# A change to a kernel

A Trainium2 kernel in raw Bass. Each change is traced through the code before it is run; then its result is given, and at the end why.

## The inputs

The reference program's inputs, by name, type and shape:

~~~text
x: float32 [8, 256, 128]
ctx_512: float32 [8, 64, 64]
g_xattn: float32 [1]
g_ffn: float32 [1]
L0_xattn_Wk: float32 [128, 128]
L0_xattn_bk: float32 [128]
L0_xattn_Wq: float32 [128, 128]
L0_xattn_bq: float32 [128]
L0_xattn_Wv: float32 [128, 128]
L0_xattn_bv: float32 [128]
L0_xattn_Wck: float32 [64, 128]
L0_xattn_bck: float32 [128]
L0_xattn_Wcq: float32 [128, 128]
L0_xattn_bcq: float32 [128]
L0_xattn_Wcv: float32 [64, 128]
L0_xattn_bcv: float32 [128]
L0_xattn_Wp: float32 [128, 128]
L0_xattn_bp: float32 [128]
L0_ffn_Wr: float32 [128, 8]
L0_ffn_br: float32 [8]
L0_ffn_ln_g: float32 [128]
L0_ffn_ln_b: float32 [128]
L0_ffn_W1: float32 [8, 128, 512]
L0_ffn_b1: float32 [8, 512]
L0_ffn_W2: float32 [8, 512, 128]
L0_ffn_b2: float32 [8, 128]
~~~

## The kernel

This version passes the check below. Parts that the changes do not touch are left out, as marked.

~~~python
from contextlib import ExitStack
import concourse.bass as bass
from concourse import mybir
ALU = mybir.AluOpType
ACT = mybir.ActivationFunctionType
AX_X = mybir.AxisListType.X
F32 = mybir.dt.float32
BF16 = mybir.dt.bfloat16
I32 = mybir.dt.int32
U32 = mybir.dt.uint32
P = 128
B = 8
T = 256
# ... lines 14 to 19 left out
E = 8
# ... lines 21 to 25 left out
R = 2 * D
# ... lines 27 to 39 left out
NRT = 16
def build(nc, a, out):
    nchunk = 4
    CT = 4
    with ExitStack() as ctx:
# ... lines 45 to 52 left out
        ps_all = ctx.enter_context(nc.psum_tensor("ps_all", [P, 8 * 512], F32))
        def pb(i, n=1):
            return ps_all[:, 512 * i:512 * (i + n)]
# ... lines 56 to 73 left out
        before = sb("before", [P, P], BF16)
# ... lines 75 to 151 left out
        fill = sb("fill", [P, E])
        fill_i = sb("fill_i", [P, E], I32)
        pos = sb("pos", [P, 2, E])
# ... lines 155 to 167 left out
        at = [0]
# ... lines 169 to 178 left out
        s_stand_sp = sem("sp_wait_stands_alone")
# ... lines 180 to 208 left out
        s_pw = [sem(f"pieces_written_{c}") for c in range(4)]
# ... lines 210 to 214 left out
        s_ldq = sem("queries_loaded")
        s_ldk = sem("keys_loaded")
        s_ones = sem("ones_made")
        s_kone = [sem("shift_rows_of_first_keys_written"), sem("shift_rows_of_keys_written")]
        s_s = sem("scores_ready")
        s_red = sem("scores_reduced")
# ... lines 221 to 223 left out
        s_n2 = sem("shift2_done")
        s_mw = sem("shift_written")
        s_mr = sem("shift_rows_loaded")
        s_stt = sem("scoresT_ready")
# ... lines 228 to 235 left out
        s_yn = sem("heads_normalised")
        s_y = sem("y_summed")
        s_yt = sem("y_transposed")
        s_yts = sem("yT_copied")
        s_xb = sem("x_plus_bias")
        s_att = sem("attention_projected")
        s_x1 = sem("x1_done")
# ... lines 243 to 249 left out
        s_zTp = sem("z_transposed")
        s_zT = sem("zT_copied")
        s_lgp = sem("logits_projected")
        s_lg = sem("logits_done")
        s_xn = sem("expert_input_done")
        s_rt = sem("routing_step")
        s_ge = sem("gate_exp_done")
        s_rkp = sem("ranks_counted")
# ... lines 258 to 268 left out
        s_hTc = sem("hidden_activated")
        s_yp = sem("expert_output_projected")
        s_yc = sem("expert_output_biased")
# ... lines 272 to 282 stand in the diff
                   (rpack[:], a["rpack"].partition_broadcast(P)),
                   (ctx_sb[:], a["ctx"].rearrange("(t p) c -> p t c", p=P))]
        NLD = 3
# ... lines 286 to 291 left out
        def _(sp):
            for c in range(nchunk):
# ... lines 294 to 299 left out
            for ty in range(2):
                sp.dma_start(q_scr[:, ty, SHIFT:QROWS, :].rearrange("b r t -> r b t"),
                             zrows[0:R].unsqueeze(1).to_broadcast([R, B, NP * T])).then_inc(s_init, 16)
# ... lines 303 to 309 left out
            def write_pieces(c):
                for j in range(3):
                    sp.wait_ge(s_p3, 3 * c + j + 1)
                    for bb in range(2):
                        b = 2 * c + bb
                        dst = k_scr[b] if j == 1 else q_scr[b, j // 2, 0:SHIFT]
                        sp.dma_start(dst.rearrange("(i r) (n t) -> (r n) i t", i=3, n=NP),
                                     piece[c % 2][:, j, :, bb * T:(bb + 1) * T]).then_inc(s_pw[c], 16)
            def load(b):
                if not isinstance(b, int) or b >= 1:
                    sp.wait_ge(s_ldq, 16 * NLD * b)
                    sp.sem_inc(s_stand_sp, 1)
                    sp.wait_ge(s_ldk, 32 * NLD * b)
                    sp.sem_inc(s_stand_sp, 1)
                for run in KRUNS:
                    for h in range(2):
                        sp.dma_start(K[run[0] + h:run[0] + run[2]:2, bass.ds(b % RING, 1), h, :, :]
                                     .rearrange("r o n t -> r (o n t)"),
                                     k_scr[bass.ds(b, 1), run[1] + h:run[1] + run[2]:2].rearrange("o r t -> r (o t)")
                                     ).then_inc(s_ldk, 16)
                for run in QRUNS:
                    sp.dma_start(QQ[run[0]:run[0] + run[2], bass.ds(b % RING, 1)].rearrange("r o y n t -> r (o y) (n t)"),
                                 q_scr[bass.ds(b, 1), :, run[1]:run[1] + run[2], :]
                                 .rearrange("o y r t -> r (o y) t")).then_inc(s_ldq, 16)
            def shifts(hf, b, half):
                sp.wait_ge(s_n2, hf + 1)
                sp.sem_inc(s_stand_sp, 1)
                sp.dma_start(m_scr[bass.ds(hf, 1)].rearrange("o i r q -> r (o i) q"), shift[:]).then_inc(s_mw, 16)
                sp.wait_ge(s_mw, 16 * (hf + 1))
                sp.sem_inc(s_stand_sp, 1)
                sp.dma_start(QQ[SHIFT:SHIFT + 2 * NS, bass.ds(b % RING, 1), :, 4 * half:4 * half + 4, :]
                             .rearrange("i o y n t -> i (o y) (n t)"),
                             m_scr[bass.ds(hf, 1)].rearrange("o i (h y r) q -> (o i h) y (r q)", h=2, y=2)
                             ).then_inc(s_mr, 16)
                sp.wait_ge(s_mr, 16 * (hf + 1))
                sp.sem_inc(s_stand_sp, 1)
            def shift_rows(slots, done):
                for h in range(2):
                    sp.dma_start(K[SHIFT + h:SHIFT + 2 * NS:2, slots, h, :, :].rearrange("r s n t -> r s (n t)"),
                                 orows[0:NS].unsqueeze(1).to_broadcast([NS, slots.stop - slots.start, NP * T])
# ... lines 350 to 352 left out
            shift_rows(slice(0, 1), s_kone[0])
# ... lines 354 to 356 left out
            sp.wait_ge(s_pw[0], 16 * 6)
            load(0)
            load_context_keys()
            write_pieces(1)
            write_pieces(2)
# ... lines 362 to 389 stand in the diff
            sp.wait_ge(s_stt, 8 * B)
            sp.dma_start(kflat[:, 0:E * (F + C)], a["bpack"].partition_broadcast(P)).then_inc(s_eb, 16)
            dead_slots(sp, range(E // 2))
            def load_block(j, v):
                if not isinstance(j, int) or j >= U:
                    sp.wait_ge(s_yc, 2 * (j - U) + 2)
                    sp.sem_inc(s_stand_sp, 1)
# ... lines 397 to 405 left out
            with sp.Fori(1, NBLK // U) as i:
# ... lines 407 to 411 left out
        def _(pool):
# ... lines 413 to 419 left out
            pool.affine_select(out=ident[:], in_=ident[:], compare_op=ALU.not_equal, fill=1.0, base=0,
                               pattern=[[-1, P]], channel_multiplier=1).then_inc(s_cst, 1)
            pool.affine_select(out=causal[:], in_=causal[:], compare_op=ALU.is_ge, fill=NEG, base=0,
                               pattern=[[-1, P]], channel_multiplier=1).then_inc(s_cst, 1)
            pool.affine_select(out=before[:], in_=before[:], compare_op=ALU.is_gt, fill=0.0, base=0,
# ... lines 425 to 436 left out
            for c in range(nchunk):
                if c == 0:
                    pool.memset(flat[:, 0:NP * T // 2], 0.0).then_inc(s_zero, 1)
# ... lines 440 to 446 left out
                for j in range(3):
                    last = 0 if j == 1 else 2
                    pool.wait_ge(s_p2b, 3 * c + j + 1)
                    if j == 0 and c >= 2:
                        pool.wait_ge(s_pw[c - 2], 16 * 6)
# ... lines 452 to 475 left out
            def v_blocks(hf, b, half):
                if not isinstance(hf, int) or hf >= 2:
                    pool.wait_ge(s_pv, hf - 1)
                    pool.sem_inc(s_stand_pool, 1)
# ... lines 480 to 482 left out
            def select(b, k):
                pool.wait_ge(s_exp, 8 * b + k + 1)
                pool.sem_inc(s_stand_pool, 1)
# ... lines 486 to 488 left out
            def y_sum(hf, half):
                pool.wait_ge(s_yn, hf + 1)
                if half == 0 and (not isinstance(hf, int) or hf >= 2):
                    pool.wait_ge(s_yt, bass_half(hf))
                pool.tensor_tensor(y_sb[:, :, 64 * half:64 * half + 64], yn[:, 0], yn[:, 1], ALU.add).then_inc(s_y, 1)
            def bass_half(hf):
                return hf // 2
            def ffn_norm(b):
# ... lines 497 to 500 left out
                if not isinstance(b, int) or b >= 1:
# ... lines 502 to 506 left out
                pool.tensor_tensor(rs[:, 1, :], rs[:, 1, :], eps2[:], ALU.add).then_inc(s_zr, 1)
                pool.wait_ge(s_zr, n0 + 4)
                pool.tensor_tensor(rs[:, 1, :], rs[:, 1, :], half_neg[:, 0:2], ALU.pow).then_inc(s_zr, 1)
            def record(b):
                pool.wait_ge(s_xn, 2 * b + 2)
                pool.sem_inc(s_stand_pool, 1)
                pool.tensor_copy(rcd[:, buf(b), :, C:2 * C], x_sb[:, bass.ds(2 * b, 2), :]).then_inc(s_xc, 1)
            def scatter(b):
                pool.wait_ge(s_xc, b + 1)
                pool.sem_inc(s_stand_pool, 1)
                pool.wait_ge(s_rt, NRT * b + NRT)
                pool.sem_inc(s_stand_pool, 1)
                for t in range(2):
                    pool.indirect_dma_start(out=xs_scr, out_offset=bass.IndirectOffsetOnAxis(
                        ap=slot[:, buf(b), t:t + 1].bitcast(U32), axis=0), in_=rcd[:, buf(b), t, :], in_offset=None
                        ).then_inc(s_sc[buf(b)], 16)
            def body(b, prev3, prev2, prev, cur):
                for k in range(NP):
                    if prev3 and k == 2:
                        record(b - 3)
                    if prev3 and k == 4:
                        scatter(b - 3)
                    if cur:
                        if k == 0:
                            v_blocks(2 * b, b, 0)
# ... lines 532 to 541 stand in the diff
                        if k == 4:
                            if not isinstance(b, int) or b >= 2:
                                pool.wait_ge(s_x1, b - 1)
                            pool.sem_inc(s_stand_pool, 1)
                            pool.tensor_tensor(
                                xb[:], x_sb[:, bass.ds(2 * b - 2, 2), :],
                                att_bias[:].unsqueeze(1).to_broadcast([P, 2, C]), ALU.add).then_inc(s_xb, 1)
            pool.wait_ge(s_zero, 10)
            pool.wait_ge(s_v, nchunk)
            pool.wait_ge(s_vc, 2)
            body(0, False, False, False, True)
            pool.wait_ge(s_abias, 1)
            body(1, False, False, True, True)
            body(2, False, True, True, True)
            with pool.Fori(3, B) as b:
                body(b, True, True, True, True)
            body(B, True, True, True, False)
            body(B + 1, True, True, False, False)
            body(B + 2, True, False, False, False)
            def write_out(j, v):
                pool.wait_ge(s_yc, 2 * j + 2)
                pool.sem_inc(s_stand_pool, 1)
                pool.indirect_dma_start(out=out, out_offset=bass.IndirectOffsetOnAxis(
                    ap=yg[v][:, C:C + 1].bitcast(U32), axis=0), in_=yg[v][:, 0:C], in_offset=None,
                    bounds_check=B * T - 1, oob_is_err=False).then_inc(s_yw[v], 16)
            with pool.Fori(0, NBLK // U) as i:
# ... lines 568 to 574 left out
        def _(act):
# ... lines 576 to 588 left out
            for c in range(nchunk):
                if c >= 2:
                    act.wait_ge(s_pw[c - 2], 16 * 6)
                for j in range(3):
# ... lines 593 to 600 left out
                    if j == 1 and c < nchunk - 1:
# ... lines 602 to 608 left out
            def exp(b, k):
                act.wait_ge(s_stt, 8 * b + k + 1)
                if not isinstance(b, int) or b >= 1:
                    act.wait_ge(s_pv, 2 * b - 1 + k // 4)
                act.activation(probs[:, k, :], pb(2 + 2 * (k % 2), 2), ACT.Exp).then_inc(s_exp, 1)
            def vc_blocks(hf, b, half):
                if not isinstance(hf, int) or hf >= 2:
# ... lines 616 to 622 left out
            def shift1(hf):
                act.wait_ge(s_mt, hf + 1)
                if not isinstance(hf, int) or hf >= 1:
                    act.wait_ge(s_mw, 16 * hf)
                act.activation(shift[:, 0, :], pb(7)[0:32, 0:P], ACT.Copy, scale=-1.0).then_inc(s_n1, 1)
            def o_copy(hf):
                act.wait_ge(s_pv, hf + 1)
                if not isinstance(hf, int) or hf >= 1:
                    act.wait_ge(s_ot, hf)
                act.copy(o_sb[:], pb(6)).then_inc(s_osb, 1)
            def yT_copy(b):
                act.wait_ge(s_yt, b + 1)
                act.copy(yT[:], pb(7)[:, 0:T]).then_inc(s_yts, 1)
# ... lines 636 to 642 stand in the diff
                            vc_blocks(2 * b, b, 0)
# ... lines 644 to 661 stand in the diff
                        xn_norm(b - 2)
            def xn_norm(b):
                act.wait_ge(s_zr, 5 * b + 5)
                if isinstance(b, int) and b == B - 1:
                    act.wait_ge(s_sc[0], 32 * (b - 1))
                elif not isinstance(b, int) or 1 <= b < B - 2:
# ... lines 668 to 671 left out
            def gate_exp(b):
                act.wait_ge(s_rt, NRT * b + 2)
                act.activation(work[:], work[:], ACT.Exp).then_inc(s_ge, 1)
# ... lines 675 to 681 stand in the diff
            with act.Fori(3, 7) as b:
                body(b, True, True, True, True)
            body(7, True, True, True, False)
            body(8, True, True, False, False)
            body(9, True, False, False, False)
            dead_slots(act, range(E // 2, E))
            def block_T(j, v):
                act.wait_ge(s_gT, j + 1)
                if not isinstance(j, int) or j >= 2:
                    act.wait_ge(s_h, j - 1)
                act.activation(xnT[v], pb(6 + v)[:, 0:P], ACT.Identity, bias=ln_b, scale=ln_g).then_inc(s_gTc, 1)
            def hidden_T(j, v):
                act.wait_ge(s_hT, j + 1)
                if not isinstance(j, int) or j >= 2:
# ... lines 696 to 705 left out
            with act.Fori(1, NBLK // U) as i:
# ... lines 707 to 712 left out
        def _(dve):
            def stats(c):
# ... lines 715 to 724 left out
                dve.tensor_scalar(rstd[:, sl], mv[:, sl, 1], EPS, None, ALU.add).then_inc(s_st, 1)
# ... lines 726 to 734 left out
            def split(c, parts=range(3)):
                for j in parts:
                    at = 3 * c + j
                    first = 2 if j == 1 else 0
                    dve.wait_ge(s_full, at + 1)
                    if c:
                        dve.wait_ge(s_p3, at - 2)
                    dve.tensor_tensor(rest[:, j, :], full[:, j, :], piece[c % 2][:, j, first, :],
                                      ALU.subtract).then_inc(s_p2, 1)
                    dve.wait_ge(s_p2, at + 1)
                    if j == 0 and c >= 2:
                        dve.wait_ge(s_pw[c - 2], 16 * 6)
                    dve.tensor_copy(piece[c % 2][:, j, 1, :], rest[:, j, :]).then_inc(s_p2b, 1)
# ... lines 748 to 755 left out
            dve.tensor_tensor(bvs[:], bv_col[:, 0:1], bv_col[:, 1:2], ALU.add).then_inc(s_bvs, 1)
# ... lines 757 to 762 left out
            for c in range(nchunk):
# ... lines 764 to 778 left out
                if c == 1:
# ... lines 780 to 782 left out
                    dve.tensor_tensor(att_bias[:], pb(7)[:, 0:C], bp_bc, ALU.add).then_inc(s_abias, 1)
                if c == 2:
                    dve.wait_ge(s_kcl, 16 * 3)
                    for h in range(2):
                        dve.tensor_scalar(Kc[:, :, h, :], Kc0.rearrange("p (n t) -> p n t", t=TC),
                                          own_rows[:, h:h + 1], one_rows[:, h:h + 1], ALU.mult,
                                          ALU.add).then_inc(s_kcpad, 1)
            def reduce(hf, j):
                g = 4 * hf + j
                at = score_banks(hf, j)[0]
                for i in range(2):
                    dve.wait_ge(s_s, 2 * g + i + 1)
                    dve.tensor_reduce(top[:, j, 8 * i:8 * i + 8], pb(at[i]).rearrange("p (g k) -> p g k", k=64), AX_X,
                                      ALU.max).then_inc(s_red, 1)
            def maxima(hf):
                Mv = M[:, 0:32].rearrange("p (h y n u) -> p y h n u", y=2, h=2, n=4)
                dve.wait_ge(s_red, 8 * hf + 8)
                if not isinstance(hf, int) or hf >= 1:
                    dve.wait_ge(s_mt, hf)
                dve.tensor_reduce(Mv[:, 0, :, :, 1].rearrange("p h n -> p n h"),
                                  top[:, :, 0:8].rearrange("p n (h g) -> p n h g", h=2), AX_X, ALU.max).then_inc(s_m, 1)
                dve.tensor_reduce(Mv[:, 0, :, :, 0].rearrange("p h n -> p n h"),
                                  top[:, :, 8:12].rearrange("p n (h g) -> p n h g", h=2), AX_X, ALU.max).then_inc(s_m, 1)
                for u in range(2):
                    dve.tensor_copy(Mv[:, 1, :, :, u].rearrange("p h n -> p n h"),
                                    top[:, :, 12 + 2 * u:14 + 2 * u]).then_inc(s_m, 1)
                dve.wait_ge(s_m, 4 * hf + 4)
            def shift2(hf):
                dve.wait_ge(s_n1, hf + 1)
                dve.scalar_tensor_tensor(out=shift[:, 1, :], in0=pb(7)[0:32, 0:P], scalar=-1.0,
                                         in1=shift[:, 0, :], op0=ALU.mult, op1=ALU.subtract).then_inc(s_n2, 1)
            def normalise(hf):
                O = pb(7).rearrange("p (g r) -> p g r", r=16)
                dve.wait_ge(s_ot, hf + 1)
                dve.reciprocal(rec[:], O[:, :, 8]).then_inc(s_rec, 1)
                dve.wait_ge(s_rec, hf + 1)
                if not isinstance(hf, int) or hf >= 1:
                    dve.wait_ge(s_y, hf)
                dve.tensor_tensor(yn[:].rearrange("p y u (g d) -> p (y u g) d", d=D), O[:, :, 0:8],
                                  rec[:].unsqueeze(2).to_broadcast([P, 32, D]), ALU.mult).then_inc(s_yn, 1)
            def x1(b):
                dve.wait_ge(s_att, b + 1)
                dve.wait_ge(s_xb, b + 1)
                dve.tensor_tensor(x_sb[:, bass.ds(2 * b, 2), :], pb(7)[:, 0:2 * C]
                                  .rearrange("p (u c) -> p u c", u=2), xb[:], ALU.add).then_inc(s_x1, 1)
            def ffn_stats(b):
                at = 3 * b
                dve.wait_ge(s_x1, b + 1)
# ... lines 831 to 833 left out
                dve.wait_ge(s_zst, at + 1)
                dve.sem_inc(s_stand_dve, 1)
# ... lines 836 to 838 left out
                dve.wait_ge(s_zst, at + 2)
                dve.tensor_scalar(rs[:, 0, :], mvz[:, :, 1], EPS, None, ALU.add).then_inc(s_zst, 1)
            def z_norm(b):
                dve.wait_ge(s_zr, 5 * b + 1)
                if not isinstance(b, int) or b >= 1:
# ... lines 844 to 847 left out
            def logits(b):
                dve.wait_ge(s_lgp, b + 1)
                dve.tensor_tensor(logit[:],
                                  pb(7)[:, 0:2 * E].rearrange("p (t e) -> p t e", t=2),
                                  br_bc.unsqueeze(1).to_broadcast([P, 2, E]), ALU.add).then_inc(s_lg, 1)
            two = lambda v: v.unsqueeze(1).to_broadcast([P, 2, E])
            each = lambda v: v.unsqueeze(2).to_broadcast([P, 2, E])
            def choose(b, n):
                at = NRT * b
                if n == 1:
                    dve.wait_ge(s_lg, b + 1)
                    dve.tensor_reduce(top1[:], logit[:], AX_X, ALU.max).then_inc(s_rt, 1)
                if n == 2:
                    dve.wait_ge(s_rt, at + 1)
                    dve.tensor_tensor(work[:], logit[:], each(top1[:]), ALU.subtract).then_inc(s_rt, 1)
                if n == 3:
                    dve.wait_ge(s_rt, at + 1)
                    dve.tensor_tensor(ties[:], logit[:], each(top1[:]), ALU.is_equal).then_inc(s_rt, 1)
                if n == 4:
                    dve.wait_ge(s_rt, at + 3)
                    dve.tensor_tensor(ties[:], ties[:], two(desc[:]), ALU.mult).then_inc(s_rt, 1)
                if n == 5:
                    dve.wait_ge(s_rt, at + 4)
                    dve.tensor_reduce(last[:], ties[:], AX_X, ALU.max).then_inc(s_rt, 1)
                if n == 6:
                    dve.wait_ge(s_rt, at + 5)
                    dve.tensor_tensor(onehot[:], two(desc[:]), each(last[:]), ALU.is_equal).then_inc(s_rt, 1)
# ... lines 875 to 899 stand in the diff
                    dve.tensor_reduce(slot_f[:], pos[:], AX_X, ALU.add).then_inc(s_rt, 1)
                if n == 14:
                    dve.tensor_copy(rcd[:, buf(b), :, 2 * C + 1].bitcast(I32), tok[:]).then_inc(s_rt, 1)
                if n == 15:
                    dve.wait_ge(s_rt, at + 14)
                    dve.tensor_scalar(tok[:], tok[:], float(T), None, ALU.add).then_inc(s_rt, 1)
# ... lines 906 to 949 stand in the diff
            dve.tensor_copy(region[:], region_i[:]).then_inc(s_pre, 1)
            dve.tensor_copy(fill[:], region_i[:]).then_inc(s_pre, 1)
            dve.tensor_scalar(iota_p[:], iota[:], float(P), None, ALU.mult).then_inc(s_pre, 1)
            dve.wait_ge(s_pre, 5)
# ... lines 954 to 963 stand in the diff
            step = [NRT * B]
            def did(ins):
                step[0] += 1
                ins.then_inc(s_rt, 1)
                dve.wait_ge(s_rt, step[0])
            dve.tensor_copy(fill_i[:], fill[:]).then_inc(s_slot, 1)
            did(dve.tensor_tensor(count[:], fill[:], region[:], ALU.subtract))
            did(dve.tensor_tensor(over[:], count[:].unsqueeze(2).to_broadcast([P, E, NT]),
                                  iota_p[:, 0:NT].unsqueeze(1).to_broadcast([P, E, NT]), ALU.is_gt))
            did(dve.tensor_reduce(nblk[:], over[:], AX_X, ALU.add))
            a_, b_ = nblk, nb[0]
            for sh in (1, 2, 4):
                dve.tensor_copy(b_[:, 0:sh], a_[:, 0:sh]).then_inc(s_rt, 1)
                step[0] += 1
                did(dve.tensor_tensor(b_[:, sh:E], a_[:, sh:E], a_[:, 0:E - sh], ALU.add))
# ... lines 979 to 981 left out
            did(dve.tensor_reduce(own_f[:], passed[:], AX_X, ALU.add))
            did(dve.tensor_scalar(own_f[:], own_f[:], float(E - 1), None, ALU.min))
            did(dve.tensor_copy(owner[:], own_f[:]))
            did(dve.tensor_scalar(jump[:], nblk[:], -float(P), float(STRIDE), ALU.mult, ALU.add))
            did(dve.tensor_tensor(passed[:], passed[:], jump[:].unsqueeze(1).to_broadcast([P, NBLK, E]), ALU.mult))
            did(dve.tensor_reduce(row_f[:], passed[:], AX_X, ALU.add))
            did(dve.tensor_tensor(row_f[:], row_f[:], iota_p[:, 0:NBLK], ALU.add))
            did(dve.tensor_scalar(row_f[:], row_f[:], float(E * STRIDE), None, ALU.min))
            dve.tensor_copy(row_i[:], row_f[:]).then_inc(s_slot, 1)
            def bias1(j, n):
                e = dve.value_load(owner[0:1, bass.ds(j, 1)], min_val=0, max_val=E - 1)
                dve.wait_ge(s_h, j + 1)
                if not isinstance(j, int) or j >= 2:
                    dve.wait_ge(s_hT, j - 1)
                dve.tensor_tensor(hid[n % 2], pb(n % 2), b1_bc[:, bass.ds(e, 1), :].rearrange("p o f -> p (o f)"),
                                  ALU.add).then_inc(s_hc, 1)
            def bias2(j, v, turn):
                e = dve.value_load(owner[0:1, bass.ds(j, 1)], min_val=0, max_val=E - 1)
                dve.wait_ge(s_yp, j + 1)
                dve.tensor_tensor(yb[v % 2], pb(4 + v % 2)[:, 0:C], b2_bc[:, bass.ds(e, 1), :]
                                  .rearrange("p o f -> p (o f)"), ALU.add).then_inc(s_yb, 1)
# ... lines 1003 to 1006 left out
                dve.scalar_tensor_tensor(out=yg[v][:, 0:C], in0=yb[v % 2], scalar=rx[v][:, 2 * C:2 * C + 1],
                                         in1=rx[v][:, C:2 * C], op0=ALU.mult, op1=ALU.add).then_inc(s_yc, 1)
# ... lines 1009 to 1026 left out
        def _(pe):
# ... lines 1028 to 1069 left out
            def pass1(hf, b, half, j):
                hp = 4 * half + j
                at, before_it = score_banks(hf, j)
                slot = bass.ds(b % RING, 1)
                k2 = K[:, slot, :, hp].rearrange("p o h t -> p (o h) t")
                q2 = QQ[:, slot, 0, hp].rearrange("p o t -> p (o t)")
                qc2 = QQ[:, slot, 1, hp].rearrange("p o t -> p (o t)")
                kc2 = Kc[:, bass.ds(hp * B + b, 1)].rearrange("p o h t -> p (o h t)")
                mask = causal[:].unsqueeze(1).to_broadcast([P, 2, P])
                b0, b1 = pb(at[0]), pb(at[1])
                if before_it is not None:
                    pe.wait_ge(s_red, 2 * before_it + 1)
                pe.matmul(b0, q2[:, P:T], k2, start=True, stop=True)
                pe.matmul(b0.rearrange("p (h t) -> p h t", h=2)[:, :, P:T], ident_bf[:], mask, start=False, stop=True,
                          skip_group_check=True).then_inc(s_s, 1)
                if before_it is not None:
                    pe.wait_ge(s_red, 2 * before_it + 2)
                pe.matmul(b1[:, 0:256], q2[:, 0:P], k2[:, :, 0:P], start=True, stop=False)
                pe.matmul(b1[:, 0:256].rearrange("p (h t) -> p h t", h=2), ident_bf[:], mask, start=False, stop=True)
                pe.matmul(b1[:, 256:384], qc2[:, 0:P], kc2, start=True, stop=True)
                pe.matmul(b1[:, 384:512], qc2[:, P:T], kc2, start=True, stop=True).then_inc(s_s, 1)
            def pass2(b, k):
                g = 8 * b + k
# ... lines 1093 to 1099 stand in the diff
                k2 = K[:, slot, :, k].rearrange("p o h t -> p (o h) t")
                q2 = QQ[:, slot, 0, k].rearrange("p o t -> p (o t)")
                qc2 = QQ[:, slot, 1, k].rearrange("p o t -> p (o t)")
                b0, b1 = pb(2 + 2 * (k % 2)), pb(3 + 2 * (k % 2))
                for hh in range(2):
                    pe.matmul(b0[:, T * hh:T * hh + T], k2[:, hh, 0:P], q2, start=True, stop=True)
                    pe.matmul(b1[:, T * hh:T * hh + P], k2[:, hh, P:T], q2[:, P:T], start=True, stop=True)
                pe.matmul(b1.rearrange("p (g q) -> p g q", q=256)[:, :, P:256], Kc[:, bass.ds(k * B + b, 1)].rearrange("p o h t -> p (o h t)"),
                          qc2.rearrange("p (g q) -> p g q", q=P), start=True, stop=True).then_inc(s_stt, 1)
            def pv(hf, half):
# ... lines 1110 to 1112 left out
                if not isinstance(hf, int) or hf >= 1:
                    pe.wait_ge(s_osb, hf)
                O = pb(6)
                for step in range(5):
                    for q in range(4):
# ... lines 1118 to 1127 left out
                        if kb == 0:
                            pe.matmul(O[rows, 0:T], lhs, pr[:, T * hh:T * hh + T], start=(hh == 0),
                                      stop=(hh == 1))
                        else:
                            pe.matmul(O[rows, P:T], lhs, pr[:, 512 + T * hh:512 + T * hh + P], start=False,
                                      stop=False)
                ins.then_inc(s_pv, 1)
            def max_T(hf):
                pe.wait_ge(s_m, 4 * hf + 4)
                pe.transpose(pb(7)[:, 0:P], M[:], ident[:]).then_inc(s_mt, 1)
# ... lines 1138 to 1147 left out
            def project(b):
                pe.wait_ge(s_yts, b + 1)
# ... lines 1150 to 1152 left out
            def z_T(b):
                pe.wait_ge(s_z, 2 * b + 2)
                for i in range(2):
                    ins = pe.transpose(pb(7)[:, P * i:P * i + P], z[:, i, :], ident[:])
                ins.then_inc(s_zTp, 1)
            def route(b):
                pe.wait_ge(s_zT, b + 1)
                for i in range(2):
                    ins = pe.matmul(pb(7)[:, E * i:E * i + E], zT[:, P * i:P * i + P], w_r, start=True, stop=True)
# ... lines 1162 to 1264 stand in the diff
                    pe.wait_ge(s_gTc, j - 1)
                pe.transpose(pb(6 + v % 2)[:, 0:P], rx[v][:, 0:C], ident[:]).then_inc(s_gT, 1)
            def expert(j):
                return pe.value_load(owner[0:1, bass.ds(j, 1)], min_val=0, max_val=E - 1)
            def hidden(j, n, e):
                pe.wait_ge(s_gTc, j + 1)
                if not isinstance(j, int) or j >= 2:
# ... lines 1272 to 1274 left out
            def hidden_T(j, v):
                pe.wait_ge(s_hc, j + 1)
                if not isinstance(j, int) or j >= 2:
# ... lines 1278 to 1281 left out
            def outp(j, v, e):
                pe.wait_ge(s_hTc, j + 1)
                if not isinstance(j, int) or j >= 2:
# ... lines 1285 to 1290 left out
            def step(j, n, turn, e):
# ... lines 1292 to 1295 left out
                if not isinstance(j, int) or j < NBLK - 1:
                    block_T(j + 1, (n + 1) % U, turn + (n + 1) // U)
                if not isinstance(j, int) or j >= 1:
                    hidden_T(j - 1, (n + 1) % 2)
                if n < U - 1 and not (isinstance(j, int) and j == NBLK - 1):
# ... lines 1301 to 1350 left out
~~~

## The check

Each version is built for the chip and then run in the instruction-level simulator with its race detector on. The run must end, and the outputs must be finite and agree with the reference within bounds. A version can fail by a data race, a semaphore race, a deadlock, NaN or inf, wrong values, a read of memory that it has not written, or a refusal by the build. The simulator fills memory that was never written with NaN and refuses most reads of bytes that still belong to an earlier tile.

## Change 1, to the kernel above

~~~diff
--- before.py
+++ after.py
@@ -272,11 +272,11 @@
         s_yw = [sem(f"output_written_{i}") for i in range(U)]
         s_yb = sem("expert_output_biased_b")
         def score_banks(hf, j):
-            if isinstance(hf, int) and hf < 3:
+            if isinstance(hf, int) and hf < 2:
                 g = 4 * hf + j
                 if g < 4:
                     return ((6, 7), (0, 5))[g % 2], g - 2 if g >= 2 else None
-                return ((2, 3), (4, 5), (0, 1))[g % 3], 3 if g < 7 else g - 3
+                return ((0, 1), (2, 3), (4, 5), (0, 1))[g - 4], 3 if g < 7 else 4
             return (0, 1), 4 * hf + j - 1
         block = ctx.enter_context(nc.Block())
         weights = [(wpack[:], a["wpack"]), (cpack[:], a["cpack"]), (cols[:], a["cols"]),
@@ -362,28 +362,27 @@
             sp.wait_ge(s_zero, 14)
             shift_rows(slice(1, RING), s_kone[1])
             load(1)
-            for c in range(1, nchunk - 1):
-                sp.wait_ge(s_pw[c], 16 * 6)
-            load(2)
             shifts(0, 0, 0)
             write_pieces(3)
-            shifts(1, 0, 1)
-            sp.wait_ge(s_pw[3], 16 * 6)
             sp.wait_ge(s_io, 4)
             sp.dma_start(xs_scr[E * STRIDE:NSLOT], zrow[:]).then_inc(s_xsz, 16)
-            def body(b, ld, m0, m1):
+            def body(b, ld, m0):
+                shifts(2 * b + 1, b, 1)
                 if ld:
-                    sp.wait_ge(s_stt, 8 * b)
-                    sp.sem_inc(s_stand_sp, 1)
+                    if not isinstance(b, int) or b >= 1:
+                        sp.wait_ge(s_stt, 8 * b)
+                        sp.sem_inc(s_stand_sp, 1)
                     load(b + 2)
                 if m0:
                     shifts(2 * b + 2, b + 1, 0)
-                if m1:
-                    shifts(2 * b + 3, b + 1, 1)
-            body(0, False, True, True)
+            sp.wait_ge(s_pw[1], 16 * 6)
+            body(0, True, True)
+            for c in range(2, nchunk):
+                sp.wait_ge(s_pw[c], 16 * 6)
             with sp.Fori(1, 6) as b:
-                body(b, True, True, True)
-            body(6, False, True, True)
+                body(b, True, True)
+            body(6, False, True)
+            body(7, False, False)
             for dst, src in ((w1, a["w1"].rearrange("e p f -> p e f")),
                              (w2, a["w2"].rearrange("e (k p) c -> p e k c", p=P))):
                 sp.dma_start(dst, src).then_inc(s_ew, 16)
@@ -532,10 +531,10 @@
                         if k == 4:
                             v_blocks(2 * b + 1, b, 1)
                         select(b, k)
-                    if prev and k == 0:
-                        y_sum(2 * b - 2, 0)
                     if prev2 and k == 1:
                         ffn_norm(b - 2)
+                    if prev and k == 1:
+                        y_sum(2 * b - 2, 0)
                     if prev:
                         if k == 3:
                             y_sum(2 * b - 1, 1)
@@ -636,7 +635,7 @@
             def zT_copy(b):
                 act.wait_ge(s_zTp, b + 1)
                 act.copy(zT[:], pb(7)[:, 0:T]).then_inc(s_zT, 1)
-            def body(b, prev2, prev, cur, m):
+            def body(b, prev2, prev, cur, p1):
                 for k in range(NP):
                     if cur:
                         if k == 2:
@@ -644,18 +643,18 @@
                         if k == 6:
                             vc_blocks(2 * b + 1, b, 1)
                         exp(b, k)
+                    if cur and k == 0:
+                        shift1(2 * b + 1)
                     if prev and k == 1:
                         o_copy(2 * b - 1)
-                    if m and k == 1:
-                        shift1(2 * b + 2)
                     if prev2 and k == 2:
                         zT_copy(b - 2)
+                    if p1 and k == 5:
+                        shift1(2 * b + 2)
+                    if cur and k == 5:
+                        o_copy(2 * b)
                     if prev2 and k == 6:
                         gate_exp(b - 2)
-                    if cur and k == 5:
-                        o_copy(2 * b)
-                    if m and k == 5:
-                        shift1(2 * b + 3)
                     if prev and k == 6:
                         yT_copy(b - 1)
                     if prev2 and k == 7:
@@ -675,7 +674,6 @@
             act.wait_ge(s_zero, 10)
             act.wait_ge(s_vc, 2)
             shift1(0)
-            shift1(1)
             body(0, False, False, True, True)
             body(1, False, True, True, True)
             body(2, True, True, True, True)
@@ -875,25 +873,25 @@
             def place(b, n):
                 at = NRT * b
                 if n == 7:
+                    dve.wait_ge(s_rkp, b + 1)
+                    dve.tensor_tensor(pos[:], pb(7)[:, T:T + 2 * E].rearrange("p (t e) -> p t e", t=2), two(fill[:]),
+                                      ALU.add).then_inc(s_rt, 1)
+                if n == 8:
+                    dve.wait_ge(s_rt, at + 7)
+                    dve.tensor_tensor(fill[:], fill[:], pb(7)[:, T + 2 * E:T + 3 * E], ALU.add).then_inc(s_rt, 1)
+                if n == 9:
                     dve.wait_ge(s_ge, b + 1)
                     dve.tensor_reduce(gate[:], work[:], AX_X, ALU.add).then_inc(s_rt, 1)
-                if n == 8:
-                    dve.wait_ge(s_rt, at + 7)
+                if n == 10:
+                    dve.wait_ge(s_rt, at + 9)
                     dve.reciprocal(gate[:], gate[:]).then_inc(s_rt, 1)
-                if n == 9:
-                    dve.wait_ge(s_rt, at + 8)
+                if n == 11:
+                    dve.wait_ge(s_rt, at + 10)
                     if isinstance(b, int) and b != B - 2:
                         dve.wait_ge(s_xn, 2 * b + 2)
                     dve.tensor_scalar(rcd[:, buf(b), :, 2 * C], gate[:], tanh_g[:, 1:2], None, ALU.mult).then_inc(s_rt, 1)
-                if n == 10:
-                    dve.wait_ge(s_rkp, b + 1)
-                    dve.tensor_tensor(pos[:], pb(7)[:, P:P + 2 * E].rearrange("p (t e) -> p t e", t=2), two(fill[:]),
-                                      ALU.add).then_inc(s_rt, 1)
-                if n == 11:
-                    dve.wait_ge(s_rt, at + 10)
-                    dve.tensor_tensor(fill[:], fill[:], pb(7)[:, P + 2 * E:P + 3 * E], ALU.add).then_inc(s_rt, 1)
                 if n == 12:
-                    dve.wait_ge(s_rt, at + 10)
+                    dve.wait_ge(s_rt, at + 7)
                     dve.tensor_tensor(pos[:], pos[:], onehot[:], ALU.mult).then_inc(s_rt, 1)
                 if n == 13:
                     dve.wait_ge(s_rt, at + 12)
@@ -906,44 +904,44 @@
                 if n == 16:
                     dve.wait_ge(s_rt, at + 13)
                     dve.tensor_copy(slot[:, buf(b)], slot_f[:]).then_inc(s_rt, 1)
-            def body(b, prev3, prev2, prev, p1a, p1b):
+            def body(b, prev3, prev2, prev, cur, p1):
                 for k in range(NP):
                     if prev3:
-                        for n in ((7,), (8,), (12,), (13, 14), (15, 16))[k] if k < 5 else ():
+                        for n in ((9, 10), (11, 12), (13, 14), (15, 16))[k] if k < 4 else ():
                             place(b - 3, n)
-                    if (p1a and k < 4) or (p1b and k >= 4):
-                        reduce(2 * b + 3 + k // 4, k % 4)
-                    if prev and k == 0:
-                        normalise(2 * b - 2)
+                    if p1:
+                        reduce(2 * b + 2 + k // 4, k % 4)
                     if prev2 and k == 0:
                         ffn_stats(b - 2)
+                    if cur and k == 0:
+                        shift2(2 * b + 1)
+                    if prev and k == 1:
+                        normalise(2 * b - 2)
                     if prev2 and k == 1:
                         z_norm(b - 2)
-                    if p1a and k == 1:
-                        shift2(2 * b + 2)
                     if prev and k == 3:
                         normalise(2 * b - 1)
                     if prev2 and k == 4:
                         logits(b - 2)
-                    if p1a and k == 5:
-                        shift2(2 * b + 3)
+                    if p1 and k == 5:
+                        shift2(2 * b + 2)
                     if prev and k == 7:
                         x1(b - 1)
-                    if (p1a and k == 3) or (p1b and k == 7):
-                        maxima(2 * b + 3 + k // 4)
-                    if prev3 and k == 1:
-                        for n in (9, 10, 11):
-                            place(b - 3, n)
+                    if p1 and k % 4 == 3:
+                        maxima(2 * b + 2 + k // 4)
                     if prev2:
-                        for n in ((1,), (2, 3), (4,), (5, 6))[k - 4] if k >= 4 else ():
+                        for n in ((1, 2), (3, 4), (5, 6), ())[k - 4] if k >= 4 else ():
                             choose(b - 2, n)
-            for hf in range(3):
+                    if prev2 and k == 7:
+                        place(b - 2, 7)
+                        place(b - 2, 8)
+            for hf in range(2):
                 for j in range(4):
                     reduce(hf, j)
                     if hf and j == 2:
                         shift2(hf - 1)
                 maxima(hf)
-                split(nchunk - 1, (hf,))
+                split(nchunk - 1, ((0,), (1, 2))[hf])
             dve.wait_ge(s_io, 6)
             dve.tensor_scalar(desc[:], iota[:, 0:E], -1.0, float(E), ALU.mult, ALU.add).then_inc(s_pre, 1)
             dve.tensor_copy(tok[:], tok_i[:]).then_inc(s_pre, 1)
@@ -954,10 +952,9 @@
             body(0, False, False, False, True, True)
             body(1, False, False, True, True, True)
             body(2, False, True, True, True, True)
-            with dve.Fori(3, 6) as b:
+            with dve.Fori(3, 7) as b:
                 body(b, True, True, True, True, True)
-            body(6, True, True, True, True, False)
-            body(7, True, True, True, False, False)
+            body(7, True, True, True, True, False)
             body(8, True, True, True, False, False)
             body(9, True, True, False, False, False)
             body(10, True, False, False, False, False)
@@ -1093,7 +1090,7 @@
                 if not isinstance(b, int) or g >= 2:
                     pe.wait_ge(s_exp, g - 1)
                 else:
-                    pe.wait_ge(s_red, 2 * (9 + g) + 2)
+                    pe.wait_ge(s_red, 2 * (5 + g) + 2)
                 if k % 4 == 0:
                     pe.wait_ge(s_mr, 16 * (2 * b + k // 4 + 1))
                 slot = bass.ds(b % RING, 1)
@@ -1162,103 +1159,103 @@
                 ins.then_inc(s_lgp, 1)
             def counts(b):
                 pe.wait_ge(s_rt, NRT * b + 6)
-                prefix, total = pb(7)[:, P:P + 2 * E], pb(7)[:, P + 2 * E:P + 3 * E]
+                prefix, total = pb(7)[:, T:T + 2 * E], pb(7)[:, T + 2 * E:T + 3 * E]
                 pe.matmul(prefix[:, 0:E], before[:], onehot[:, 0, :], start=True, stop=True)
                 pe.matmul(prefix[:, E:2 * E], before[:], onehot[:, 1, :], start=True, stop=False)
                 pe.matmul(prefix[:, E:2 * E], ones_bf[:], onehot[:, 0, :], start=False, stop=True)
                 pe.matmul(total, ones_bf[:], onehot[:, 0, :], start=True, stop=False)
                 pe.matmul(total, ones_bf[:], onehot[:, 1, :], start=False, stop=True).then_inc(s_rkp, 1)
-            def body(b, prev3, prev2, prev, cur, p1a, p1b):
+            def body(b, prev3, prev2, prev, cur, p1):
                 for k in range(NP):
                     if cur:
                         pass2(b, k)
-                    if p1a and k < 4:
-                        pass1(2 * b + 3, b + 1, 1, k)
-                    if p1b and k >= 4:
-                        if k == 4:
-                            pe.wait_ge(s_ldq, 16 * NLD * (b + 3))
-                            pe.wait_ge(s_ldk, 32 * NLD * (b + 3))
-                        pass1(2 * b + 4, b + 2, 0, k - 4)
-                    if prev and k == 0:
+                    if p1:
+                        if k == 0:
+                            pe.wait_ge(s_ldq, 16 * NLD * (b + 2))
+                            pe.wait_ge(s_ldk, 32 * NLD * (b + 2))
+                            if isinstance(b, int) and b == 0:
+                                pe.wait_ge(s_kone[1], 32)
+                        pass1(2 * b + 2 + k // 4, b + 1, k // 4, k % 4)
+                    if cur and k == 0:
+                        if prev3:
+                            pe.wait_ge(s_rt, NRT * (b - 3) + 8)
                         if prev2:
                             pe.wait_ge(s_x1, b - 1)
+                        elif not prev:
+                            pe.wait_ge(s_n2, 1)
+                        else:
+                            pe.wait_ge(s_n2, 2 * b + 1)
+                        max_T(2 * b + 1)
+                    if prev and k == 1:
+                        if cur:
+                            pe.wait_ge(s_n2, 2 * b + 2)
+                        else:
+                            pe.wait_ge(s_rt, NRT * (b - 3) + 8)
+                            pe.wait_ge(s_x1, b - 1)
                         o_T(2 * b - 2)
-                    if prev and k == 1:
                         pv(2 * b - 1, 1)
-                    if prev and k == 1:
+                    if prev and k == 2:
                         pe.wait_ge(s_yn, 2 * b - 1)
-                    if prev3 and k == 1:
-                        if not prev2:
-                            pe.wait_ge(s_lg, b - 2)
-                        counts(b - 3)
-                    if p1a and k == 1:
-                        max_T(2 * b + 2)
-                    if prev3 and k == 2:
-                        pe.wait_ge(s_rt, NRT * (b - 3) + 11)
+                    if prev2 and k == 2 and not prev:
+                        pe.wait_ge(s_rt, NRT * (b - 3) + 8)
+                        pe.wait_ge(s_x1, b - 1)
                     if prev2 and k == 2:
-                        if p1a:
-                            pe.wait_ge(s_n2, 2 * b + 3)
-                        elif prev:
-                            pe.wait_ge(s_yn, 2 * b - 1)
-                        else:
-                            pe.wait_ge(s_x1, b - 1)
                         z_T(b - 2)
                     if prev and k == 3:
                         if prev2:
                             pe.wait_ge(s_zT, b - 1)
-                        elif p1a:
-                            pe.wait_ge(s_n2, 2 * b + 3)
                         o_T(2 * b - 1)
                     if prev2 and k == 4:
                         if prev:
                             pe.wait_ge(s_yn, 2 * b)
                         route(b - 2)
-                    if cur and k == 5:
-                        pv(2 * b, 0)
-                    if p1a and k == 5:
+                    if p1 and k == 5:
                         if prev2:
                             pe.wait_ge(s_lg, b - 1)
                         elif prev:
                             pe.wait_ge(s_yn, 2 * b)
                         else:
-                            pe.wait_ge(s_n2, 3)
-                        max_T(2 * b + 3)
+                            pe.wait_ge(s_n2, 2)
+                        max_T(2 * b + 2)
+                    if cur and k == 5:
+                        pv(2 * b, 0)
                     if prev and k == 6:
-                        if p1a:
-                            pe.wait_ge(s_n2, 2 * b + 4)
+                        if p1:
+                            pe.wait_ge(s_n2, 2 * b + 3)
                         else:
                             pe.wait_ge(s_lg, b - 1)
                         y_T(b - 1)
+                    if prev2 and k == 7:
+                        if prev:
+                            pe.wait_ge(s_yts, b)
+                        else:
+                            pe.wait_ge(s_lg, b - 1)
+                        counts(b - 2)
                     if prev and k == 7:
                         project(b - 1)
             pe.wait_ge(s_abias, 1)
             pe.wait_ge(s_vc, 2)
             pe.wait_ge(s_kcpad, 2)
-            for hf in range(3):
-                if hf % 2 == 0:
-                    pe.wait_ge(s_ldq, 16 * NLD * (hf // 2 + 1))
-                    pe.wait_ge(s_ldk, 32 * NLD * (hf // 2 + 1))
-                    pe.wait_ge(s_kone[hf // 2], 32)
+            pe.wait_ge(s_ldq, 16 * NLD)
+            pe.wait_ge(s_ldk, 32 * NLD)
+            pe.wait_ge(s_kone[0], 32)
+            for hf in range(2):
                 if hf == 1:
                     pe.wait_ge(s_full, 3 * nchunk)
                     pe.wait_ge(s_v, nchunk)
                 for j in range(4):
-                    pass1(hf, hf // 2, hf % 2, j)
+                    pass1(hf, 0, hf, j)
                     if hf and j == 1:
-                        if hf == 2:
-                            pe.wait_ge(s_n2, 1)
-                        max_T(hf - 1)
-            pe.wait_ge(s_n2, 2)
-            body(0, False, False, False, True, True, True)
-            body(1, False, False, True, True, True, True)
-            body(2, False, True, True, True, True, True)
-            with pe.Fori(3, 6) as b:
-                body(b, True, True, True, True, True, True)
-            body(6, True, True, True, True, True, False)
-            body(7, True, True, True, True, False, False)
-            body(8, True, True, True, False, False, False)
-            body(9, True, True, False, False, False, False)
-            body(10, True, False, False, False, False, False)
+                        max_T(0)
+            body(0, False, False, False, True, True)
+            body(1, False, False, True, True, True)
+            body(2, False, True, True, True, True)
+            with pe.Fori(3, 7) as b:
+                body(b, True, True, True, True, True)
+            body(7, True, True, True, True, False)
+            body(8, True, True, True, False, False)
+            body(9, True, True, False, False, False)
+            body(10, True, False, False, False, False)
             def block_T(j, v, turn):
                 pe.wait_ge(s_rx[v], 16 * (turn + 1))
                 if not isinstance(j, int) or j >= 2:
~~~

### Trace

1. The diff, hunk by hunk.
 - `score_banks`: prologue table now covers hf 0 and 1 only, banks 0-7.
 - SP: `load(2)` moves into `body(0)`; `shifts(2b+1)` leads each body; `s_pw` waits split; `body(7)` is added.
 - Pool: `ffn_norm` before `y_sum`, which moves to k=1.
 - ACT: `shift1(2b+1)` at k=0, `shift1(2b+2)` at k=5; prologue `shift1(1)` dropped.
 - DVE: `place` renumbered, counts read at `pb(7)[:, T:...]`; 7 and 8 run one body earlier; reduces run one half earlier; prologue has two halves, and split 3 is regrouped.
 - PE: `pass2` constant 9 to 5; counts columns and time; the bank 7 order and its waits; prologue and loop bounds.

2. Does each prologue bank wait for its own previous reader? g=0..3 use (6,7),(0,5),(6,7),(0,5). g=4 uses (0,1) with predecessor 3: `s_red` >= 7 covers bank 0. g=5 uses (2,3), new. g=6 uses (4,5): bank 5 was g=3's second bank and `s_red` >= 8 covers it. g=7 uses (0,1) with predecessor 4: 9 and 10. hf=2, j=0 gets predecessor 7, also (0,1). `pass2` g=0 (banks 2,3) waits 2*5+2=12, g=5's reduces; g=1 (4,5) waits 14, g=6's. All match.

3. Does `load(2)` read pieces not yet written? Batches 2 and 3 are chunk 1, and `sp.wait_ge(s_pw[1], 16 * 6)` stands before `body(0)`; body 1 loads 3, and chunks 2 and 3 are awaited before the loop, whose b=1..5 loads 3..7. Slot reuse: `load(b+2)` waits `s_stt` >= 8b, so pass 2 of batch b-1 is over; skipping it at b=0 leaves 0, which holds anyway. Zeroed shift rows are loaded before pass 1, and `shifts(2b+2)` follows `s_n2`, hence the reduces of that half. PE's `s_ldq` >= 48(b+2) cannot be filled by the next load, which itself waits for that value.

4. Can the prologue lock? PE's hf=1 waits `s_full` 12; the printed split of j=1,2 depends on `s_full`, not the reverse. PE then does g=4, g=5 and `max_T(0)`; DVE reduces g=4..6 and takes `shift2(0)`, ACT's `shift1(0)` needing only `s_mt` 1. SP's `shifts(0)` follows, then `write_pieces(3)` after DVE's `split(3,(1,2))`. PE `body(0)`, k=0: pass2 needs `s_mr` 16, given; pass1 g=8 needs `s_red` 15, given; `s_n2` 1, then `max_T(1)`. ACT does exp(0,0), `shift1(1)` (`s_mw` 16); DVE reduces g=8 before `shift2(1)`. At k=4 `s_mr` 32 comes from SP `shifts(1,0,1)`, first in its body. No cycle.

5. Bank 7 in a middle trip, b=4. k=0: PE waits `s_rt` 16+8=24 and `s_x1` 3, then `max_T(9)`. k=1: `s_n2` 10, then `o_T(6)`. k=2: `s_yn` 7, `z_T(2)`. k=3: `s_zT` 3, `o_T(7)`. k=4: `s_yn` 8, `route(2)`. k=5: `s_lg` 3, `max_T(10)`. k=6: `s_n2` 11, `y_T(3)`. k=7: `s_yts` 4, `counts(2)`, `project(3)`. Each wait names the reader of the tenant before. Early trips: b=1, k=0 waits `s_n2` 3 (`shift2(2)`); b=1, k=5 waits `s_yn` 2; b=2, k=0 waits `s_x1` 1.

6. Could `project(3)` overwrite the counts, or PE write the bank while DVE reads it? Counts occupy columns 256 to 279; `x1` reads `pb(7)[:, 0:2*C]`, and `y_sum`'s two 64-column halves indicate C=128, so project has 0 to 255. On the engines: the Trainium skill's PSUM page says a TensorE write and a VectorE read of one bank and quadrant collide even on different columns. DVE at k=7 runs `x1(3)` first, which waits `s_att` from project; `place(2, 7)` comes after it. PE's next write waits `s_rt` 2*16+8=40. The collision is excluded.

7. Do `s_rt` numbers stay exact? DVE order per batch: choose 1..6 at k=4..6, place 7,8 at k=7, place 9..16 in the next body's k=0..3. The next batch's choose starts at k=4. So every at+n is the nth increment. New waits: 8 on at+7, 10 on at+9, 11 on at+10, 12 on at+7 (pos), 13 on at+12, 16 on at+13. The VectorE page says that the DRAIN does not make a same-engine read after write safe, and these waits, apart from 8's, order such pairs; 8's orders place 7's read of `fill` before place 8 overwrites it. `work` is not overwritten by choose 2 until place 9 has read it.

8. Place 11 writes `rcd` in the loop without a printed wait; may the earlier scatter still be reading it? The `32 * (b - 1)` wait on `s_sc[0]` at b=7 fits six scatters 0..5 in buffer 0, with batch 6 apart. In trip b, DVE's k=0 `shift2(2b+1)` waits ACT's `shift1` of the same trip, issued after `xn_norm(b-3)` at the previous k=7, which carries the scatter wait in its left-out branch. Place 11 runs at k=1, behind that. Batches 4, 5 and 7 are int and wait `s_xn`; batch 3, now in the loop, has the shift chain.

9. Does steady state lock? DVE k=0 `shift2(2b+1)` needs ACT exp(b,0), which needs pass2(b,0) and `s_pv` 2b-1 from the preceding trip; `max_T(2b+1)` needs maxima from DVE's preceding k=7. `reduce(2b+2,0)` precedes `shift2`, so PE's k=1 pass 1 proceeds. Pool k=1: `ffn_norm(b-2)` needs DVE's k=0 stats, then `y_sum(2b-2)` needs normalise at k=1; DVE `z_norm` needs `s_zr` from ffn_norm, which is issued first. ACT's k=6 `gate_exp` needs choose 2 at DVE k=4; only later does PE's counts need choose 6. Left-out lines of `ffn_norm` and `ffn_stats` cannot be checked.

10. The tail. Body 7: `shift2(15)`, no pass 1, k=6 waits `s_lg` 6. Body 8, k=1: `s_rt` 5*16+8 and `s_x1` 7, then `o_T(14)`. Body 9, k=2: `s_rt` 6*16+8, `s_x1` 8, then `z_T(7)`; k=7 `s_lg` 8, counts(7). DVE body 10 does place 9..16 of batch 7 with `s_ge` 8 from ACT body 9. SP bodies 6 and 7 issue shifts 13, 14, 15. Halves total 16 on all engines.

11. Weighing: no fault was found. The riskiest new access is DVE's read of the counts in bank 7 beside project; `dve.wait_ge(s_att, b + 1)` in the preceding `x1` and PE's `pe.wait_ge(s_rt, NRT * (b - 3) + 8)` close it. The residual risk sits in left-out lines of the reordered norm steps. The forecast is a pass.

Verdict before the run: it passes the check (chance of passing: 86 in 100).

### Result

The version passed the check.

## Why change 1 passed

A near version failed with a data race:

~~~text
PsumBankConflict: PSUM bank conflict (core 0): DVE READ(ps_all) and the earlier PE WRITE(ps_all) both use PSUM bank 7, partitions 0-31, and nothing orders them: the earlier instruction is PE instruction #570 and engine DVE is only synchronized with PE instructions through #568.
Prior Instruction I-4587 :  PE Matmult out=[dt.float32@ps_all_set+3712:[[4096, 128], [1, 128]]] in=[dt.float32@ident_set:[[128, 128], [1, 128]], dt.float32@z_set+128:[[256, 128], [1, 128]]] start_tensor_calc=True stop_tensor_calc=True is_transpose=True tile_size=(128, 128) tile_position=(0, 0)  update:S[z_transposed]++1
[cut]
~~~

From that version to this one (the hunks that bear on the fault; one other is left out):

~~~diff
--- before.py
+++ after.py
@@ -874,23 +874,23 @@
                 at = NRT * b
                 if n == 7:
+                    dve.wait_ge(s_rkp, b + 1)
+                    dve.tensor_tensor(pos[:], pb(7)[:, T:T + 2 * E].rearrange("p (t e) -> p t e", t=2), two(fill[:]),
+                                      ALU.add).then_inc(s_rt, 1)
+                if n == 8:
+                    dve.wait_ge(s_rt, at + 7)
+                    dve.tensor_tensor(fill[:], fill[:], pb(7)[:, T + 2 * E:T + 3 * E], ALU.add).then_inc(s_rt, 1)
+                if n == 9:
                     dve.wait_ge(s_ge, b + 1)
                     dve.tensor_reduce(gate[:], work[:], AX_X, ALU.add).then_inc(s_rt, 1)
-                if n == 8:
-                    dve.wait_ge(s_rt, at + 7)
+                if n == 10:
+                    dve.wait_ge(s_rt, at + 9)
                     dve.reciprocal(gate[:], gate[:]).then_inc(s_rt, 1)
-                if n == 9:
-                    dve.wait_ge(s_rt, at + 8)
+                if n == 11:
+                    dve.wait_ge(s_rt, at + 10)
                     if isinstance(b, int) and b != B - 2:
                         dve.wait_ge(s_xn, 2 * b + 2)
                     dve.tensor_scalar(rcd[:, buf(b), :, 2 * C], gate[:], tanh_g[:, 1:2], None, ALU.mult).then_inc(s_rt, 1)
-                if n == 10:
-                    dve.wait_ge(s_rkp, b + 1)
-                    dve.tensor_tensor(pos[:], pb(7)[:, P:P + 2 * E].rearrange("p (t e) -> p t e", t=2), two(fill[:]),
-                                      ALU.add).then_inc(s_rt, 1)
-                if n == 11:
-                    dve.wait_ge(s_rt, at + 10)
-                    dve.tensor_tensor(fill[:], fill[:], pb(7)[:, P + 2 * E:P + 3 * E], ALU.add).then_inc(s_rt, 1)
                 if n == 12:
-                    dve.wait_ge(s_rt, at + 10)
+                    dve.wait_ge(s_rt, at + 7)
                     dve.tensor_tensor(pos[:], pos[:], onehot[:], ALU.mult).then_inc(s_rt, 1)
                 if n == 13:
@@ -908,5 +908,5 @@
                 for k in range(NP):
                     if prev3:
-                        for n in ((7,), (8,), (), (12,), (13, 14), (15, 16))[k] if k < 6 else ():
+                        for n in ((9, 10), (11, 12), (13, 14), (15, 16))[k] if k < 4 else ():
                             place(b - 3, n)
                     if p1:
@@ -930,10 +930,10 @@
                     if p1 and k % 4 == 3:
                         maxima(2 * b + 2 + k // 4)
-                    if prev3 and k == 2:
-                        for n in (9, 10, 11):
-                            place(b - 3, n)
                     if prev2:
-                        for n in ((1,), (2, 3), (4,), (5, 6))[k - 4] if k >= 4 else ():
+                        for n in ((1, 2), (3, 4), (5, 6), ())[k - 4] if k >= 4 else ():
                             choose(b - 2, n)
+                    if prev2 and k == 7:
+                        place(b - 2, 7)
+                        place(b - 2, 8)
             for hf in range(2):
                 for j in range(4):
@@ -1160,5 +1160,5 @@
             def counts(b):
                 pe.wait_ge(s_rt, NRT * b + 6)
-                prefix, total = pb(7)[:, P:P + 2 * E], pb(7)[:, P + 2 * E:P + 3 * E]
+                prefix, total = pb(7)[:, T:T + 2 * E], pb(7)[:, T + 2 * E:T + 3 * E]
                 pe.matmul(prefix[:, 0:E], before[:], onehot[:, 0, :], start=True, stop=True)
                 pe.matmul(prefix[:, E:2 * E], before[:], onehot[:, 1, :], start=True, stop=False)
@@ -1178,4 +1178,6 @@
                         pass1(2 * b + 2 + k // 4, b + 1, k // 4, k % 4)
                     if cur and k == 0:
+                        if prev3:
+                            pe.wait_ge(s_rt, NRT * (b - 3) + 8)
                         if prev2:
                             pe.wait_ge(s_x1, b - 1)
@@ -1189,4 +1191,5 @@
                             pe.wait_ge(s_n2, 2 * b + 2)
                         else:
+                            pe.wait_ge(s_rt, NRT * (b - 3) + 8)
                             pe.wait_ge(s_x1, b - 1)
                         o_T(2 * b - 2)
@@ -1194,14 +1197,9 @@
                     if prev and k == 2:
                         pe.wait_ge(s_yn, 2 * b - 1)
-                    if prev3 and k == 2:
-                        if not prev2:
-                            pe.wait_ge(s_lg, b - 2)
-                        elif not prev:
-                            pe.wait_ge(s_x1, b - 1)
-                        counts(b - 3)
+                    if prev2 and k == 2 and not prev:
+                        pe.wait_ge(s_rt, NRT * (b - 3) + 8)
+                        pe.wait_ge(s_x1, b - 1)
                     if prev2 and k == 2:
                         z_T(b - 2)
-                    if prev3 and k == 3:
-                        pe.wait_ge(s_rt, NRT * (b - 3) + 11)
                     if prev and k == 3:
                         if prev2:
@@ -1228,4 +1226,10 @@
                             pe.wait_ge(s_lg, b - 1)
                         y_T(b - 1)
+                    if prev2 and k == 7:
+                        if prev:
+                            pe.wait_ge(s_yts, b)
+                        else:
+                            pe.wait_ge(s_lg, b - 1)
+                        counts(b - 2)
                     if prev and k == 7:
                         project(b - 1)
~~~

The place most easily broken is PSUM bank 7, where the router's counts now live at columns `T:T + 3 * E`, among transposes and projections. The deciding rule, given by the message and by the PSUM page, is that a TensorE write and a VectorE read of one bank and quadrant must be ordered, whatever the columns.

In the near version `counts(b - 3)` was issued at k=2, directly before `z_T(b - 2)`, and the wait for the counts' readers, `pe.wait_ge(s_rt, NRT * (b - 3) + 11)`, stood only at k=3. The PE write that the message prints is a transpose of `z` with `update:S[z_transposed]++1`, so `z_T` could write while DVE read. The DVE read is cut from the message; likely it is `place` 10 or 11, reading `pb(7)`.

Here `counts(b - 2)` runs at k=7 after `pe.wait_ge(s_yts, b)`, or after `pe.wait_ge(s_lg, b - 1)` in body 9, which has no `project`. Elsewhere `project(b - 1)` follows, but DVE takes `x1(b - 1)`, which waits `s_att`, before `place(b - 2, 7)`. For batches 0 to 6, PE's next tenant waits `pe.wait_ge(s_rt, NRT * (b - 3) + 8)`: at k=0 before `max_T`, at k=1 before `o_T` when no current batch remains, at k=2 before `z_T` in body 9.

On a chip. No chip run of this version is shown, and a pass in the simulator leaves that open.

The trace in hindsight. Steps 5 and 6 decided it: bank 7's order, `x1` before `place`, and the `s_rt` wait of 40 for batch 2.

Step 1 is false in "reduces run one half earlier": a body now reduces halves 2b+2 and 2b+3 in place of 2b+3 and 2b+4, so a given half is reduced half a body later.

Step 7 is false in counting "13 on at+12, 16 on at+13" among the new waits: the diff leaves both lines as they were. Its count of `s_rt` stands.

Step 8 rested on ACT's left-out scatter wait, step 6 guessed C=128, and step 9 left the norm lines open. The pass settles these for the simulator only.

To carry over: when a result is moved into a PSUM bank that several stages share, check that each later TensorE write to that bank, on each loop and tail path, waits for the VectorE read of it, even at other columns, or, at other columns, is itself waited for before that read.
